# A change to a kernel

A Trainium2 kernel in raw Bass. Each change is traced through the code before it is run; then its result is given, and at the end why.

## The inputs

From the reference program:

~~~python
kernel_name = 'mk_seq_postln_d1_jaxref_r8_d8bcbc'
_drawn_inputs = setup_inputs
def setup_inputs(seed: int=0):
    np.random.seed(seed)
    _w = jnp.asarray
    def _L0_attn_setup():
        import jax, jax.numpy as jnp
        import numpy as np
        NUM_HEADS = 16
        key = jax.random.key(seed)
        ks = jax.random.split(key, 5)
        B, S, D = (2, 256, 128)
        q = jax.random.normal(ks[0], (B, S, D), dtype=jnp.float32)
        k = jax.random.normal(ks[1], (B, S, D), dtype=jnp.float32)
        v = jax.random.normal(ks[2], (B, S, D), dtype=jnp.float32)
        in_w = jax.random.normal(ks[3], (3 * D, D), dtype=jnp.float32) * 0.02
        qkv_bias = jnp.zeros((3 * D,), dtype=jnp.float32)
        out_w = jax.random.normal(ks[4], (D, D), dtype=jnp.float32) * 0.02
        out_b = jnp.zeros((D,), dtype=jnp.float32)
        return {'q': q, 'k': k, 'v': v, 'in_w': in_w, 'qkv_bias': qkv_bias, 'out_w': out_w, 'out_b': out_b}
    _L0_attn_in = _L0_attn_setup()
    def _L0_ffn_setup():
        import jax, jax.numpy as jnp
        import numpy as np
        DIM = 128
        HIDDEN = 384
        SCALE = 1.0 / 127.0
        def _dequant(w_int, dtype):
            return w_int.astype(dtype) * jnp.asarray(SCALE, dtype)
        key = jax.random.key(seed)
        k_x, k_g, k_u, k_d = jax.random.split(key, 4)
        x = jax.random.normal(k_x, (4, 256, DIM), dtype=jnp.float32)
        w_gate = jax.random.randint(k_g, (HIDDEN, DIM), -127, 128, dtype=jnp.int32)
        w_up = jax.random.randint(k_u, (HIDDEN, DIM), -127, 128, dtype=jnp.int32)
        w_down = jax.random.randint(k_d, (DIM, HIDDEN), -127, 128, dtype=jnp.int32)
        return {'x': x, 'w_gate': w_gate, 'w_up': w_up, 'w_down': w_down}
    _L0_ffn_in = _L0_ffn_setup()
    _d = {'L0_attn_q': _L0_attn_in['q'], 'L0_attn_k': _L0_attn_in['k'], 'L0_attn_v': _L0_attn_in['v'], 'L0_attn_in_w': _L0_attn_in['in_w'], 'L0_attn_qkv_bias': _L0_attn_in['qkv_bias'], 'L0_attn_out_w': _L0_attn_in['out_w'], 'L0_attn_out_b': _L0_attn_in['out_b'], 'L0_ffn_w_gate': _L0_ffn_in['w_gate'], 'L0_ffn_w_up': _L0_ffn_in['w_up'], 'L0_ffn_w_down': _L0_ffn_in['w_down']}
    _x0 = _d['L0_attn_q']
    _d['L0_attn_q'] = jax.random.normal(jax.random.fold_in(jax.random.key(seed), 1), (8, 512, 128), dtype=_x0.dtype)
    del _x0
    return _d
def setup_inputs(seed=0):
    import zlib
    import numpy as np
    out = dict(_drawn_inputs(seed))
    spreads = {'L0_attn_qkv_bias': (0.0, 0.1), 'L0_attn_out_b': (0.0, 0.1)}
    factors = {'L0_attn_in_w': 8.0}
    for name, (base, spread) in spreads.items():
        noise = np.random.default_rng([zlib.crc32(name.encode()), seed]).standard_normal(out[name].shape)
        drawn = base * np.exp(spread * noise) if base else spread * noise
        out[name] = jnp.asarray(drawn.astype(out[name].dtype))
    for name, factor in factors.items():
        out[name] = (out[name] * factor).astype(out[name].dtype)
    return out
~~~

## The kernel

This version passes the check below. Parts that the changes do not touch are left out, as marked.

~~~python
from contextlib import ExitStack
import numpy as np
import concourse.bass as bass
from concourse import mybir
ALU = mybir.AluOpType
ACT = mybir.ActivationFunctionType
AX = mybir.AxisListType
F32 = mybir.dt.float32
BF16 = mybir.dt.bfloat16
I32 = mybir.dt.int32
P = 128
H = 16
HD = 8
G = 4
J = H // G
NT = 4
EPS = 1e-5
WEIGHT_SCALE = 1.0 / 127.0
PRODUCTS = 6
ROWS = HD * PRODUCTS
SHIFT_ROW = 96
SCORE_ROWS = 96
BANKS = 3
OROWS = 32
TWO_ONES = float(np.uint32(0x3F803F80).view(np.float32))
def transformer_layer(nc, x, in_w, qkv_bias, out_w, out_b, w_gate, w_up, w_down, out):
    B, S, D = x.shape
    HID = w_gate.shape[0]
    C = HID // P
    assert D == P and S == NT * P and HID == C * P and D == H * HD
    SCALING = float(HD) ** 0.5
    q_scratch = nc.dram_tensor("q_scratch", (B, P, PRODUCTS, S), BF16, kind="Internal").ap()
    k_scratch = nc.dram_tensor("k_scratch", (B, P, PRODUCTS, S), BF16, kind="Internal").ap()
    o_scratch = nc.dram_tensor("o_scratch", (B, H, OROWS, S), F32, kind="Internal").ap()
    r_scratch = nc.dram_tensor("r_scratch", (B, H, S), F32, kind="Internal").ap()
    x_rows = x.rearrange("b (t p) d -> b p t d", p=P)
    out_rows = out.rearrange("b (t p) d -> b p t d", p=P)
    q_stacks = q_scratch.rearrange("b (g j d) c s -> b g (d c) j s", g=G, j=J)
    k_stacks = k_scratch.rearrange("b (g j d) c s -> b g (d c) j s", g=G, j=J)
    with ExitStack() as ctx:
# ... lines 41 to 44 left out
        def sem(name):
            return ctx.enter_context(nc.semaphore(name))
        ident = sb("ident", [P, P])
        in_w_sb = sb("in_w_sb", [P, 3, P])
        out_w_sb = sb("out_w_sb", [P, P])
        w_int = sb("w_int", [P, 3, C, P], I32)
        w_deq = sb("w_deq", [P, 3, C, P])
        wT = sb("wT", [P, 4, P])
        gateT = sb("gateT", [P, C * P])
        upT = sb("upT", [P, C * P])
        downT = sb("downT", [P, C, P])
        bias_col = sb("bias_col", [P, 3])
        bias_q = sb("bias_q", [P, 1])
# ... lines 58 to 63 left out
        xT = sb("xT", [P, S])
        q_full = sb("q_full", [P, S])
        k_full = sb("k_full", [P, S])
        q_rest = sb("q_rest", [P, S])
        k_rest = sb("k_rest", [P, S])
        q_parts = sb("q_parts", [P, 3, S], BF16)
        k_parts = sb("k_parts", [P, 3, S], BF16)
        v_rows = sb("v_rows", [P, NT, P])
        q_stack = sb("q_stack", [P, G, J, S], BF16)
        k_stack = sb("k_stack", [P, G, J, S], BF16)
        v_ones = sb("v_ones", [P, G, NT, J, OROWS])
        neg_max = sb("neg_max", [P, 2, J * NT])
        shift_parts = sb("shift_parts", [J * NT, 2, P], BF16)
        probs = sb("probs", [P, 2, J, S])
        o_raw = sb("o_raw", [P, 2, S])
        oT = sb("oT", [P, S])
        sums = sb("sums", [P, H * S // P])
        recips = sb("recips", [P, H * S // P])
        recip_rows = sb("recip_rows", [P, S])
        oT_norm = sb("oT_norm", [P, S])
# ... lines 84 to 92 left out
        x1T = sb("x1T", [P, S])
        tanh = sb("tanh", [P, S])
        gated = sb("gated", [P, S])
        up_rows = sb("up_rows", [P, S])
        hidden = sb("hidden", [P, C, S])
        result = sb("result", [P, NT, P])
        ps_b = psum("ps_b", [P, BANKS, S])
        ps_a = psum("ps_a", [P, BANKS, S])
# ... lines 101 to 111 stand in the diff
        w_transposed = sem("w_transposed")
        w_ready = sem("w_ready")
        ffn_w_loaded = sem("ffn_w_loaded")
        xT_made = sem("xT_made")
        xT_kept = sem("xT_kept")
        q_made = sem("q_made")
        k_made = sem("k_made")
        q_kept = sem("q_kept")
        k_kept = sem("k_kept")
        q_chain = sem("q_chain")
        k_chain = sem("k_chain")
        v_made = sem("v_made")
        v_kept = sem("v_kept")
        v_filled = sem("v_filled")
        q_stored = sem("q_stored")
        k_stored = sem("k_stored")
        stack_filled = [sem(f"stack_filled{g}") for g in range(G)]
# ... lines 129 to 163 left out
        y2_mv = sem("y2_mv")
        var2_ready = sem("var2_ready")
        rstd2_ready = sem("rstd2_ready")
# ... lines 167 to 172 stand in the diff
            post = not known or i >= 1
            v_ahead = not known or i + 1 <= LAST
            proj = not known or i + 2 <= LAST
            return rest, post, v_ahead, proj
        def since(tile, before):
            if tile >= BANKS or before == 0:
                return BANKS
# ... lines 180 to 185 stand in the diff
            with eng.Fori(2, B - 2) as i:
                batch_round(i)
            batch_round(B - 2)
            batch_round(B - 1)
        block = ctx.enter_context(nc.Block())
        @block.sync
# ... lines 192 to 198 stand in the diff
            def load_x(n):
# ... lines 200 to 222 stand in the diff
                sp.wait_ge(shift_split, 2 * (G * i + ahead) + 2)
                for c in range(2):
                    row = q_stack[SHIFT_ROW + c:SHIFT_ROW + c + 1, g, :, :].rearrange("o j s -> o (j s)")
                    sp.dma_start(row, shift_parts[:, c, :]).then_inc(shift_filled[g], 16)
            def store_o(i, behind):
                g = G - behind
                sp.wait_ge(o_kept, G * i + g + 1)
                sp.dma_start(o_scratch[i, J * g:J * g + J].rearrange("j r s -> (j r) s"), o_raw[:, g % 2, :]
                             ).then_inc(o_stored[g % 2], 16)
            def normalizer(n):
# ... lines 233 to 241 left out
                sp.dma_start(recip_rows[:, :],
                             r_scratch[n].rearrange("h (o s) -> h o s", o=1).to_broadcast([H, HD, S])
                             ).then_inc(recip_loaded, 16)
            def reload_x(n):
                if not isinstance(n, int) or n >= 1:
# ... lines 247 to 249 left out
                sp.wait_ge(result_made, n + 1)
                sp.dma_start(out_rows[n], result[:, :, :]).then_inc(result_stored, 16)
# ... lines 252 to 264 stand in the diff
                    if exists(i, g + 3):
                        if not (isinstance(i, int) and i == 0 and g == 0):
                            sp.wait_ge(b_scored, 16 * (G * i + g))
# ... lines 268 to 274 stand in the diff
                    elif post:
                        store_o(i - 1, 1)
                    if g == 0 and post:
# ... lines 278 to 280 left out
                        store_result(i - 2)
                    if g == 2 and proj:
# ... lines 283 to 288 stand in the diff
            reload_x(LAST)
            store_result(LAST - 1)
            for half in range(2):
                ts = slice(2 * half, 2 * half + 2)
# ... lines 293 to 296 left out
        def _(pe):
            pe.wait_ge(ident_made, 1)
# ... lines 299 to 304 stand in the diff
            def turn_x(n):
                pe.wait_ge(x_loaded, 16 * n + 16)
# ... lines 307 to 321 stand in the diff
                g = ahead % G
                a = 16 * (G * i + ahead) + 4 * t + j
                free = a - since(tile, before) + 1
                if not isinstance(free, int) or free > 0:
                    pe.wait_ge(a_reduced, free)
                pe.matmul(ps_a[:, tile % BANKS, :], q_stack[0:SCORE_ROWS, g, j, t * P:(t + 1) * P],
                          k_stack[0:SCORE_ROWS, g, j, :], start=True, stop=True).then_inc(a_scored, 1)
            def wait_stack(i, ahead):
                pe.wait_ge(stack_filled[ahead % G], 32 * (i + ahead // G) + 32)
            def score_b(i, g, t, j):
                tile = 4 * (NT * g + t) + j
                free = 64 * i + tile - since(tile, 64) + 1
                if not isinstance(free, int) or free > 0:
                    pe.wait_ge(exp_done, free)
                pe.matmul(ps_b[:, tile % BANKS, :], k_stack[:, g, j, t * P:(t + 1) * P], q_stack[:, g, j, :],
                          start=True, stop=True).then_inc(b_scored, 1)
            def weigh_values(i, slot):
                g, t = slot // NT, slot % NT
                pe.wait_ge(exp_done, 4 * (16 * i + slot) + 4)
                if t == 0:
                    pe.wait_ge(v_filled, G * i + g + 1)
                    if not isinstance(i, int) or G * i + g >= 1:
                        pe.wait_ge(o_kept, G * i + g)
                for j in range(J):
                    last = pe.matmul(ps_o[OROWS * j:OROWS * j + OROWS, :], v_ones[:, g, t, j, :],
                                     probs[:, t % 2, j, :], start=(t == 0), stop=(t == NT - 1))
                last.then_inc(pv_done, 1)
            def turn_shift(i, ahead):
                pe.wait_ge(a_reduced, 16 * (G * i + ahead) + 16)
                pe.transpose(ps_m[0:J * NT, 0:P], neg_max[:, ahead % 2, :], ident[:, :]).then_inc(shift_turned, 1)
            def project_out(n):
                pe.wait_ge(o_normed, n + 1)
                for t in range(NT):
                    last = pe.matmul(ps_m[:, t * P:(t + 1) * P], oT_norm[:, t * P:(t + 1) * P], wT[:, 3, :],
                                     start=True, stop=True)
                last.then_inc(out_made, 1)
            def turn_x1(n):
                pe.wait_ge(x1_made, n + 1)
                for t in range(NT):
                    last = pe.transpose(ps_m[:, t * P:(t + 1) * P], x1[:, t, :], ident[:, :])
                last.then_inc(x1T_made, 1)
            def gate(n, c, bank):
                pe.wait_ge(x1T_kept, n + 1)
                pe.matmul(bank, gateT[:, c * P:(c + 1) * P], x1T[:, :], start=True, stop=True
                          ).then_inc(gate_made, 1)
            def up(n, c, bank):
                pe.matmul(bank, upT[:, c * P:(c + 1) * P], x1T[:, :], start=True, stop=True
                          ).then_inc(up_made, 1)
            def down(n, half, bank):
                pe.wait_ge(hidden_done, C * n + C)
                for t in (2 * half, 2 * half + 1):
                    for c in range(C):
                        last = pe.matmul(bank[:, t * P:(t + 1) * P], hidden[:, c, t * P:(t + 1) * P],
# ... lines 375 to 403 stand in the diff
                rest, post, v_ahead, proj = whole(i)
                n = i - 1
                if slot == 0 and rest:
                    split_of(i, 1)
                    down(i - 2, 0, ps_m)
                if slot == 1 and rest:
                    pe.wait_ge(y2_made, 2 * (i - 2) + 1)
                    down(i - 2, 1, ps_m)
                if slot == 2 and v_ahead:
# ... lines 413 to 426 stand in the diff
                    else:
                        split_of(i, 2)
                    project_out(n)
# ... lines 430 to 436 stand in the diff
                if slot == 9 and post:
                    gate(n, 0, ps_m[:, :])
                if slot == 10 and post:
                    pe.wait_ge(gated_done, C * n + 1)
                    up(n, 0, ps_m[:, :])
                if slot == 12 and post:
                    if exists(i, 4):
                        split_of(i, 4)
                    else:
                        pe.wait_ge(up_kept, C * n + 1)
                    gate(n, 1, ps_m[:, :])
                if slot == 13 and post:
                    pe.wait_ge(gated_done, C * n + 2)
                    up(n, 1, ps_m[:, :])
                if slot == 14 and post:
                    pe.wait_ge(up_kept, C * n + 2)
                    gate(n, 2, ps_m[:, :])
                if slot == 15 and post:
                    pe.wait_ge(gated_done, C * n + 3)
# ... lines 456 to 462 stand in the diff
                elif g == 1:
                    if proj:
                        pe.wait_ge(xT_kept, i + 3)
                    elif v_ahead:
                        pe.wait_ge(v_kept, i + 2)
                    else:
                        pe.wait_ge(y2_made, 2 * (i - 1))
                elif g == 2:
                    if proj:
# ... lines 472 to 500 stand in the diff
            rounds(pe, batch_round)
            weigh_values(LAST, G * NT - 1)
            pe.wait_ge(up_kept, C * LAST)
            down(LAST - 1, 0, ps_m)
            pe.wait_ge(y2_made, 2 * (LAST - 1) + 1)
            down(LAST - 1, 1, ps_m)
# ... lines 507 to 510 left out
            for c in range(C):
                gate(LAST, c, ps_b[:, c, :])
                up(LAST, c, ps_a[:, c, :])
            pe.wait_ge(o_kept, G * B)
            for half, bank in enumerate((ps_o, ps_m)):
                down(LAST, half, bank)
        @block.scalar
        def _(act):
            with nc.allow_non_contiguous_dma(reason="a bias per partition, 384 numbers once"):
                act.dma_start(bias_col[:, :], qkv_bias.rearrange("(c p) -> p c", p=P)).then_inc(bias_loaded, 16)
            bias_2d = qkv_bias.rearrange("(a n) -> a n", a=1)
            act.dma_start(v_bias[:, :], bias_2d[:, 2 * P:3 * P].to_broadcast([P, P])).then_inc(bias_loaded, 16)
            act.dma_start(o_bias[:, :], out_b.rearrange("(a n) -> a n", a=1).to_broadcast([P, P])
                          ).then_inc(bias_loaded, 16)
            def keep_weights(w, dst, src):
                act.wait_ge(w_transposed, w + 1)
                act.copy(dst, src).then_inc(w_ready, 1)
            def keep_xT(n):
                act.wait_ge(xT_made, n + 1)
# ... lines 530 to 555 stand in the diff
                if j == 0 and (not isinstance(s, int) or s >= 2):
                    act.wait_ge(pv_done, s - 1)
                act.activation(probs[:, slot % 2, j, :], ps_b[:, (4 * slot + j) % BANKS, :], ACT.Exp
                               ).then_inc(exp_done, 1)
            def keep_o(i, g):
                act.wait_ge(pv_done, NT * (G * i + g) + NT)
                if not isinstance(i, int) or G * i + g >= 2:
                    act.wait_ge(o_stored[g % 2], 16 * (2 * i + g // 2))
                act.copy(o_raw[:, g % 2, :], ps_o[:, :]).then_inc(o_kept, 1)
            def keep_x1T(n):
                act.wait_ge(x1T_made, n + 1)
                act.copy(x1T[:, :], ps_m[:, :]).then_inc(x1T_kept, 1)
            def gate_tanh(n, c):
                act.wait_ge(gate_made, C * n + c + 1)
                if not isinstance(n, int) or C * n + c >= 1:
                    act.wait_ge(gated_done, C * n + c)
                act.activation(tanh[:, :], ps_m[:, :], ACT.Tanh, scale=0.5).then_inc(tanh_done, 1)
            def keep_up(n, c):
                act.wait_ge(up_made, C * n + c + 1)
                if not isinstance(n, int) or C * n + c >= 1:
# ... lines 576 to 594 stand in the diff
                    g, t = slot // NT, slot % NT
                    exponentials(i, slot, 0)
# ... lines 597 to 609 stand in the diff
                        gate_tanh(i - 1, (10, 13, 15).index(slot))
                    if post and slot in (11, 14):
# ... lines 612 to 616 left out
                    elif t == 0 and (not isinstance(i, int) or i > 0):
# ... lines 618 to 623 left out
            for c in range(C):
                act.wait_ge(gate_made, C * LAST + c + 1)
# ... lines 626 to 638 stand in the diff
                dve.wait_ge(chain, 3 * n + 1)
                dve.tensor_copy(parts[:, 1, :], rest[:, :]).then_inc(chain, 1)
                dve.wait_ge(chain, 3 * n + 2)
                dve.tensor_tensor(parts[:, 2, :], rest[:, :], parts[:, 1, :], ALU.subtract).then_inc(chain, 1)
            def maxima(i, ahead, t, j, tile):
                a = 16 * (G * i + ahead) + 4 * t + j
                dve.wait_ge(a_scored, a + 1)
                dve.tensor_reduce(neg_max[:, ahead % 2, NT * j + t:NT * j + t + 1], ps_a[:, tile % BANKS, :],
                                  AX.X, ALU.max, negate=True).then_inc(a_reduced, 1)
            def split_shift(i, ahead):
                u = G * i + ahead
                dve.wait_ge(shift_turned, u + 1)
                if not isinstance(i, int) or u >= 1:
# ... lines 652 to 654 left out
                dve.tensor_copy(shift_parts[:, 0, :], ps_m[0:J * NT, 0:P]).then_inc(shift_split, 1)
                dve.wait_ge(shift_split, 2 * u + 1)
                dve.tensor_tensor(shift_parts[:, 1, :], ps_m[0:J * NT, 0:P], shift_parts[:, 0, :],
                                  ALU.subtract).then_inc(shift_split, 1)
            def reciprocals(n):
                dve.wait_ge(o_loaded, 32 * n + 32)
                if not isinstance(n, int) or n >= 1:
                    dve.wait_ge(recip_stored, 16 * n)
                dve.reciprocal(recips[:, :], sums[:, :]).then_inc(recip_done, 1)
            def moments(y, ts, done):
                for t in ts:
                    last = dve.bn_stats(stats[:, t, :], y[:, t, :])
                last.then_inc(done, 1)
            def aggregate(ts, aggregated):
                for t in ts:
                    last = dve.bn_aggr(mean_var[:, t, :], stats[:, t, :])
                last.then_inc(aggregated, 1)
            def normalize(dst, y, ts, done):
                for t in ts:
                    last = dve.tensor_scalar(dst[:, t, :], y[:, t, :], mean_var[:, t, 0:1], rstd[:, t:t + 1],
                                             ALU.subtract, ALU.mult)
                last.then_inc(done, 1)
            def residual_1(n):
                dve.wait_ge(out_made, n + 1)
                dve.wait_ge(x_bias_added, n + 1)
                dve.tensor_tensor(y1[:, :, :], ps_m[:, :].rearrange("p (t n) -> p t n", t=NT),
                                  x_biased[:, :, :], ALU.add).then_inc(y1_made, 1)
            def gate_product(n, c, t, bank, out):
                dve.wait_ge(tanh_done, C * n + c + 1)
                if not isinstance(n, int) or C * n + c >= 1:
                    dve.wait_ge(hidden_done, C * n + c)
                dve.scalar_tensor_tensor(out=out, in0=t, scalar=1.0, in1=bank, op0=ALU.add, op1=ALU.mult
                                         ).then_inc(gated_done, 1)
            def residual_2(n, half, bank):
                dve.wait_ge(down_made, 2 * n + half + 1)
                ts = slice(2 * half, 2 * half + 2)
                dve.tensor_tensor(y2[:, ts, :], bank[:, 2 * half * P:2 * (half + 1) * P]
                                  .rearrange("p (t n) -> p t n", t=2), x1[:, ts, :], ALU.add
                                  ).then_inc(y2_made, 1)
            def finish_rows(n):
                dve.wait_ge(rstd2_ready, n + 1)
# ... lines 696 to 715 stand in the diff
                        residual_2(i - 2, 1, ps_m)
                        dve.wait_ge(y2_made, 2 * (i - 1))
# ... lines 718 to 721 left out
                    if slot == 6 and post:
                        residual_1(i - 1)
                    if slot == 7 and post:
                        dve.wait_ge(y1_stats, i)
# ... lines 726 to 752 stand in the diff
                residual_2(n, half, ps_m)
            dve.wait_ge(y2_made, 2 * LAST)
# ... lines 755 to 766 left out
            for c in range(C):
                gate_product(LAST, c, probs[:, 0, c, :], ps_b[:, c, :], probs[:, 1, c, :])
# ... lines 769 to 771 left out
                dve.tensor_tensor(hidden[:, c, :], probs[:, 1, c, :], ps_a[:, c, :], ALU.mult
                                  ).then_inc(hidden_done, 1)
            dve.wait_ge(result_stored, 16 * LAST)
            for half, bank in enumerate((ps_o, ps_m)):
                ts = (2 * half, 2 * half + 1)
                residual_2(LAST, half, bank)
# ... lines 778 to 784 left out
        def _(pool):
            pool.memset(ident[:, :], 0.0).then_inc(ident_zero, 1)
# ... lines 787 to 798 stand in the diff
                pool.wait_ge(kept, 2 * n + 2)
                pool.tensor_tensor(rest[:, :], full[:, :], parts[:, 0, :], ALU.subtract).then_inc(chain, 1)
                pool.wait_ge(chain, 3 * n + 1)
                pool.tensor_tensor(parts[:, 1, :], rest[:, :], one[:, :].to_broadcast([P, S]), ALU.mult
                                   ).then_inc(chain, 1)
                pool.wait_ge(chain, 3 * n + 2)
                pool.tensor_tensor(parts[:, 2, :], rest[:, :], parts[:, 1, :], ALU.subtract).then_inc(chain, 1)
            def lay_values(i, ahead):
                g = ahead % G
                cols = slice(J * HD * g, J * HD * (g + 1))
                pool.wait_ge(v_kept, i + ahead // G + 1)
                pool.tensor_tensor(v_ones[:, g, :, :, 0:HD],
                                   v_rows[:, :, cols].rearrange("p t (j d) -> p t j d", j=J),
                                   v_bias[:, cols].rearrange("p (o j d) -> p o j d", o=1, j=J)
                                   .to_broadcast([P, NT, J, HD]), ALU.add).then_inc(v_filled, 1)
            def add_out_bias(n):
                pool.wait_ge(x_reloaded, 16 * n + 16)
                if not isinstance(n, int) or n >= 1:
                    pool.wait_ge(y1_made, n)
                pool.tensor_tensor(x_biased[:, :, :], x_again[:, :, :],
                                   o_bias[:, :].rearrange("p (o n) -> p o n", o=1).to_broadcast([P, NT, P]),
                                   ALU.add).then_inc(x_bias_added, 1)
            def divide_o(n):
                pool.wait_ge(recip_loaded, 16 * n + 16)
                pool.wait_ge(o_loaded, 32 * n + 32)
                if not isinstance(n, int) or n >= 1:
                    pool.wait_ge(out_made, n)
                pool.tensor_tensor(oT_norm[:, :], oT[:, :], recip_rows[:, :], ALU.mult).then_inc(o_normed, 1)
# ... lines 827 to 831 left out
            def multiply_up(n, c):
                pool.wait_ge(gated_done, C * n + c + 1)
                pool.wait_ge(up_kept, C * n + c + 1)
                if c == 0 and (not isinstance(n, int) or n >= 1):
                    pool.wait_ge(down_made, 2 * n)
# ... lines 837 to 842 stand in the diff
                    if g == 0 and rest:
                        multiply_up(i - 2, 2)
                    if exists(i, g + 3):
                        if not (isinstance(i, int) and i == 0 and g == 0):
# ... lines 847 to 850 left out
                    if g == 0 and post:
                        add_out_bias(i - 1)
                    if g == 1:
                        if post:
                            divide_o(i - 1)
                        if proj:
                            split_parts(i + 2, q_full, q_rest, q_parts, q_kept, q_chain)
                        if post:
                            inverse_deviation(i - 1, y1_mv, var1_ready, rstd1_ready)
                    if g == 2 and proj:
                        split_parts(i + 2, k_full, k_rest, k_parts, k_kept, k_chain)
                    if g == 2 and post:
                        multiply_up(i - 1, 0)
                    if g == 3 and post:
# ... lines 865 to 891 left out
~~~

## The check

Each version is built for the chip and then run in the instruction-level simulator with its race detector on. The run must end, and the outputs must be finite and agree with the reference within bounds. A version can fail by a data race, a semaphore race, a deadlock, NaN or inf, wrong values, a read of memory that it has not written, or a refusal by the build. The simulator fills memory that was never written with NaN and refuses most reads of bytes that still belong to an earlier tile.

## Change 1, to the kernel above

~~~diff
--- before.py
+++ after.py
@@ -101,11 +101,13 @@
         ps_o = psum("ps_o", [P, S])
         ps_m = psum("ps_m", [P, S])
         w_loaded = sem("w_loaded")
+        out_w_loaded = sem("out_w_loaded")
         bias_loaded = sem("bias_loaded")
         x_loaded = sem("x_loaded")
         ident_zero = sem("ident_zero")
         ident_made = sem("ident_made")
-        stacks_zero = sem("stacks_zero")
+        stack0_set = sem("stack0_set")
+        stacks_set = sem("stacks_set")
         const_made = sem("const_made")
         bias_q_made = sem("bias_q_made")
         w_scaled = sem("w_scaled")
@@ -167,6 +169,8 @@
         result_made = sem("result_made")
         result_stored = sem("result_stored")
         LAST = B - 1
+        EARLY = 21
+        CATCH_UP = 2 * 16 + 16 * G - EARLY - 16 * G
         def whole(i):
             known = isinstance(i, int)
             rest = not known or i >= 2
@@ -180,6 +184,16 @@
             return min(n for n in range(tile + 1, tile + before + 1) if (before + tile - n) % BANKS == tile % BANKS)
         def exists(i, unit_ahead):
             return not isinstance(i, int) or G * i + unit_ahead < G * B
+        def tiles_of(i, slot, j):
+            if isinstance(i, int) and i == 0:
+                extra = min(max(slot - 3, 0), CATCH_UP)
+                first = EARLY + 4 * slot + j + extra
+                count = 2 if j == J - 1 and 3 <= slot < 3 + CATCH_UP else 1
+                return [(a // 16, a // 4 % 4, a % 4, a) for a in range(first, first + count)]
+            ahead = slot // NT + 2
+            return [(ahead, slot % NT, j, 4 * slot + j)] if exists(i, ahead) else []
+        def turn_slot(i, g):
+            return (3, 7, 10, 14)[g] if isinstance(i, int) and i == 0 else NT * g
         def rounds(eng, batch_round):
             batch_round(0)
             batch_round(1)
@@ -192,7 +206,7 @@
         def _(sp):
             sp.dma_start(x_in[:, :, :], x_rows[0]).then_inc(x_loaded, 16)
             sp.dma_start(in_w_sb[:, :, :], in_w.rearrange("(c p) d -> p c d", p=P)).then_inc(w_loaded, 16)
-            sp.dma_start(out_w_sb[:, :], out_w).then_inc(w_loaded, 16)
+            sp.dma_start(out_w_sb[:, :], out_w).then_inc(out_w_loaded, 16)
             sp.dma_start(w_int[:, 0, :, :], w_gate.rearrange("(c p) d -> p c d", p=P)).then_inc(ffn_w_loaded, 16)
             sp.dma_start(w_int[:, 1, :, :], w_up.rearrange("(c p) d -> p c d", p=P)).then_inc(ffn_w_loaded, 16)
             sp.dma_start(w_int[:, 2, :, :], w_down.rearrange("p (c n) -> p c n", c=C)).then_inc(ffn_w_loaded, 16)
@@ -200,23 +214,34 @@
                 sp.wait_ge(xT_made, n)
                 sp.dma_start(x_in[:, :, :], x_rows[n]).then_inc(x_loaded, 16)
             def store_q(n):
-                sp.wait_ge(q_chain, 3 * n + 3)
-                sp.dma_start(q_scratch[n, :, 0:3, :], q_parts[:, 0:3, :]).then_inc(q_stored, 16)
-                sp.dma_start(q_scratch[n, :, 3:5, :], q_parts[:, 0:2, :]).then_inc(q_stored, 16)
-                sp.dma_start(q_scratch[n, :, 5:6, :], q_parts[:, 0:1, :]).then_inc(q_stored, 16)
+                groups = ((5, 6), (3, 5), (0, 3)) if isinstance(n, int) else ((0, 3), (3, 5), (5, 6))
+                for c, end in groups:
+                    if not isinstance(n, int):
+                        if c == 0:
+                            sp.wait_ge(q_chain, 3 * n + 3)
+                    elif c == 5:
+                        sp.wait_ge(q_kept, 2 * n + 2)
+                    else:
+                        sp.wait_ge(q_chain, 3 * n + end - c)
+                    sp.dma_start(q_scratch[n, :, c:end, :], q_parts[:, 0:end - c, :]).then_inc(q_stored, 16)
             def store_k(n):
-                sp.wait_ge(k_chain, 3 * n + 3)
-                sp.dma_start(k_scratch[n, :, 0:3, :], k_parts[:, 0:1, :].to_broadcast([P, 3, S])
-                             ).then_inc(k_stored, 16)
-                sp.dma_start(k_scratch[n, :, 3:5, :], k_parts[:, 1:2, :].to_broadcast([P, 2, S])
-                             ).then_inc(k_stored, 16)
-                sp.dma_start(k_scratch[n, :, 5:6, :], k_parts[:, 2:3, :]).then_inc(k_stored, 16)
+                for part, c, end in ((0, 0, 3), (1, 3, 5), (2, 5, 6)):
+                    if not isinstance(n, int):
+                        if part == 0:
+                            sp.wait_ge(k_chain, 3 * n + 3)
+                    elif part == 0:
+                        sp.wait_ge(k_kept, 2 * n + 2)
+                    else:
+                        sp.wait_ge(k_chain, 3 * n + 1 + part)
+                    sp.dma_start(k_scratch[n, :, c:end, :],
+                                 k_parts[:, part:part + 1, :].to_broadcast([P, end - c, S])).then_inc(k_stored, 16)
             def fill_stacks(i, ahead):
                 n, g = i + ahead // G, ahead % G
                 if g == 0 or isinstance(i, int):
                     sp.wait_ge(q_stored, 48 * n + 48)
+                sp.dma_start(q_stack[0:ROWS, g, :, :], q_stacks[n, g]).then_inc(stack_filled[g], 16)
+                if g == 0 or isinstance(i, int):
                     sp.wait_ge(k_stored, 48 * n + 48)
-                sp.dma_start(q_stack[0:ROWS, g, :, :], q_stacks[n, g]).then_inc(stack_filled[g], 16)
                 sp.dma_start(k_stack[0:ROWS, g, :, :], k_stacks[n, g]).then_inc(stack_filled[g], 16)
             def fill_shift(i, ahead):
                 g = ahead % G
@@ -252,13 +277,14 @@
             load_x(1)
             store_q(0)
             store_k(0)
-            sp.wait_ge(stacks_zero, 3)
-            for ahead in range(2):
-                fill_stacks(0, ahead)
+            sp.wait_ge(stack0_set, 2)
+            fill_stacks(0, 0)
+            sp.wait_ge(stacks_set, 2)
+            fill_stacks(0, 1)
             fill_stacks(0, 2)
-            fill_shift(0, 0)
             store_q(1)
             store_k(1)
+            fill_shift(0, 0)
             def batch_round(i):
                 rest, post, v_ahead, proj = whole(i)
                 for g in range(G):
@@ -268,7 +294,8 @@
                         fill_stacks(i, g + 3)
                     if g == 0 and proj:
                         load_x(i + 2)
-                    if exists(i, g + 1):
+                    late = turn_slot(i, g) > NT * g
+                    if exists(i, g + 1) and not late:
                         fill_shift(i, g + 1)
                     if g > 0:
                         store_o(i, G - g + 1)
@@ -283,6 +310,8 @@
                         store_q(i + 2)
                     if g == 3 and proj:
                         store_k(i + 2)
+                    if exists(i, g + 1) and late:
+                        fill_shift(i, g + 1)
             rounds(sp, batch_round)
             store_o(LAST, 1)
             normalizer(LAST)
@@ -299,6 +328,8 @@
             def turn_ffn_weights():
                 for w in range(3):
                     pe.wait_ge(w_scaled, w + 1)
+                    if w == 0:
+                        pe.wait_ge(w_ready, 2)
                     for c in range(C):
                         last = pe.transpose(ps_b[:, w, c * P:(c + 1) * P], w_deq[:, w, c, :], ident[:, :])
                     last.then_inc(w_transposed, 1)
@@ -307,15 +338,14 @@
                 for t in range(NT):
                     last = pe.transpose(ps_m[:, t * P:(t + 1) * P], x_in[:, t, :], ident[:, :])
                 last.then_inc(xT_made, 1)
-            def project_q(n):
+            def project_q(n, bank):
                 pe.wait_ge(xT_kept, n + 1)
-                pe.matmul(ps_m[:, :], wT[:, 0, :], xT[:, :], start=True, stop=True).then_inc(q_made, 1)
-            def project_k(n):
-                pe.wait_ge(q_kept, 2 * n + 2)
-                pe.matmul(ps_m[:, :], wT[:, 1, :], xT[:, :], start=True, stop=True).then_inc(k_made, 1)
-            def project_v():
+                pe.matmul(bank, wT[:, 0, :], xT[:, :], start=True, stop=True).then_inc(q_made, 1)
+            def project_k(n, bank):
+                pe.matmul(bank, wT[:, 1, :], xT[:, :], start=True, stop=True).then_inc(k_made, 1)
+            def project_v(bank):
                 for t in range(NT):
-                    last = pe.matmul(ps_m[:, t * P:(t + 1) * P], xT[:, t * P:(t + 1) * P], wT[:, 2, :],
+                    last = pe.matmul(bank[:, t * P:(t + 1) * P], xT[:, t * P:(t + 1) * P], wT[:, 2, :],
                                      start=True, stop=True)
                 last.then_inc(v_made, 1)
             def score_a(i, ahead, t, j, tile, before):
@@ -375,29 +405,32 @@
                                          downT[:, c, :], start=(c == 0), stop=(c == C - 1))
                 last.then_inc(down_made, 1)
             turn_x(0)
-            pe.wait_ge(w_loaded, 32)
-            for c in range(3):
-                pe.transpose(ps_b[:, 0, c * P:(c + 1) * P], in_w_sb[:, c, :], ident[:, :])
-            pe.transpose(ps_b[:, 0, 3 * P:4 * P], out_w_sb[:, :], ident[:, :]).then_inc(w_transposed, 1)
+            pe.wait_ge(w_loaded, 16)
+            for c in range(2):
+                last = pe.transpose(ps_b[:, 0, c * P:(c + 1) * P], in_w_sb[:, c, :], ident[:, :])
+            last.then_inc(w_transposed, 1)
+            pe.wait_ge(out_w_loaded, 16)
+            pe.transpose(ps_b[:, 1, 0:P], in_w_sb[:, 2, :], ident[:, :])
+            pe.transpose(ps_b[:, 1, P:2 * P], out_w_sb[:, :], ident[:, :]).then_inc(w_transposed, 1)
             pe.wait_ge(w_ready, 1)
-            project_q(0)
-            project_k(0)
-            pe.wait_ge(k_kept, 2)
-            project_v()
+            project_q(0, ps_a[:, 0, :])
+            project_k(0, ps_a[:, 1, :])
+            turn_x(1)
+            pe.wait_ge(w_ready, 2)
+            project_v(ps_a[:, 2, :])
+            project_q(1, ps_o[:, :])
+            project_k(1, ps_m[:, :])
             turn_ffn_weights()
             pe.wait_ge(v_kept, 1)
-            turn_x(1)
-            project_q(1)
-            project_k(1)
-            for ahead in range(2):
-                wait_stack(0, ahead)
-                for t in range(NT):
-                    for j in range(J):
-                        score_a(0, ahead, t, j, 16 * ahead + 4 * t + j, 0)
-                if ahead == 0:
+            for a in range(EARLY):
+                if a % 16 == 0:
+                    wait_stack(0, a // 16)
+                score_a(0, a // 16, a // 4 % 4, a % 4, a, 0)
+                if a == 16:
                     pe.wait_ge(k_kept, 4)
                     turn_shift(0, 0)
-            pe.wait_ge(w_ready, 4)
+            pe.wait_ge(w_ready, 5)
+            pe.wait_ge(q_kept, 4)
             def split_of(i, ahead):
                 pe.wait_ge(shift_split, 2 * (G * i + ahead) + 2)
             def misc(i, slot):
@@ -413,14 +446,17 @@
                     if rest:
                         pe.wait_ge(y2_made, 2 * (i - 1))
                     else:
-                        split_of(i, 1)
-                    project_v()
+                        split_of(i, 1 if post else 0)
+                    project_v(ps_m)
                 if slot == 3 and proj:
                     pe.wait_ge(v_kept, i + 2)
+                    if not post:
+                        split_of(i, 1)
                     turn_x(i + 2)
                 if slot == 4 and proj:
-                    split_of(i, 2)
-                    project_q(i + 2)
+                    if post:
+                        split_of(i, 2)
+                    project_q(i + 2, ps_m[:, :])
                 if slot == 5 and post:
                     if proj:
                         pe.wait_ge(q_kept, 2 * (i + 2) + 2)
@@ -430,7 +466,9 @@
                 if slot == 6 and proj:
                     if post:
                         pe.wait_ge(y1_made, i)
-                    project_k(i + 2)
+                    else:
+                        pe.wait_ge(q_kept, 2 * (i + 2) + 2)
+                    project_k(i + 2, ps_m[:, :])
                 if slot == 8 and post:
                     split_of(i, 3)
                     turn_x1(n)
@@ -456,7 +494,14 @@
                     up(n, 2, ps_m[:, :])
             def free_for_shift(i, g):
                 rest, post, v_ahead, proj = whole(i)
-                if g == 0:
+                if not post:
+                    if g == 0:
+                        pe.wait_ge(v_kept, i + 2)
+                    elif g == 1:
+                        pe.wait_ge(k_kept, 2 * (i + 2) + 2)
+                    else:
+                        split_of(i, g)
+                elif g == 0:
                     split_of(i, 0)
                     if rest:
                         pe.wait_ge(up_kept, C * (i - 2) + C)
@@ -472,29 +517,26 @@
                         pe.wait_ge(k_kept, 2 * (i + 2) + 2)
                     else:
                         pe.wait_ge(y1_made, i)
-                elif post:
+                else:
                     pe.wait_ge(up_kept, C * (i - 1) + 1)
-                else:
-                    split_of(i, 3)
             def batch_round(i):
-                before = 2 * 16 if isinstance(i, int) and i == 0 else 64
+                before = {0: 0, 1: 6 * 16}.get(i, 64) if isinstance(i, int) else 64
                 for slot in range(G * NT):
                     g, t = slot // NT, slot % NT
-                    ahead = g + 2
                     if t == 0:
                         pe.wait_ge(shift_filled[g], 32 * i + 32)
-                        if exists(i, ahead):
-                            wait_stack(i, ahead)
                     for j in range(J):
-                        if exists(i, ahead):
-                            score_a(i, ahead, t, j, 4 * slot + j, before)
+                        for ahead, query, head, tile in tiles_of(i, slot, j):
+                            if query == 0 and head == 0:
+                                wait_stack(i, ahead)
+                            score_a(i, ahead, query, head, tile, before)
                         score_b(i, g, t, j)
                         if j == 1:
                             if slot > 0:
                                 weigh_values(i, slot - 1)
                             elif not isinstance(i, int) or i > 0:
                                 weigh_values(i - 1, G * NT - 1)
-                            if t == 0 and exists(i, g + 1):
+                            if slot == turn_slot(i, g) and exists(i, g + 1):
                                 free_for_shift(i, g)
                                 turn_shift(i, g + 1)
                     misc(i, slot)
@@ -530,26 +572,26 @@
                 if not isinstance(n, int) or n >= 1:
                     act.wait_ge(v_made, n)
                 act.copy(xT[:, :], ps_m[:, :]).then_inc(xT_kept, 1)
-            def keep_q(n):
+            def keep_q(n, bank):
                 act.wait_ge(q_made, n + 1)
                 if not isinstance(n, int) or n >= 1:
                     act.wait_ge(q_stored, 48 * n)
-                act.activation(q_full[:, :], ps_m[:, :], ACT.Identity, bias=bias_q[:, :], scale=1.0 / SCALING
+                act.activation(q_full[:, :], bank, ACT.Identity, bias=bias_q[:, :], scale=1.0 / SCALING
                                ).then_inc(q_kept, 1)
-                act.activation(q_parts[:, 0, :], ps_m[:, :], ACT.Identity, bias=bias_q[:, :], scale=1.0 / SCALING
+                act.activation(q_parts[:, 0, :], bank, ACT.Identity, bias=bias_q[:, :], scale=1.0 / SCALING
                                ).then_inc(q_kept, 1)
-            def keep_k(n):
+            def keep_k(n, bank):
                 act.wait_ge(k_made, n + 1)
                 if not isinstance(n, int) or n >= 1:
                     act.wait_ge(k_stored, 48 * n)
-                act.activation(k_full[:, :], ps_m[:, :], ACT.Identity, bias=bias_col[:, 1:2]).then_inc(k_kept, 1)
-                act.activation(k_parts[:, 0, :], ps_m[:, :], ACT.Identity, bias=bias_col[:, 1:2]
+                act.activation(k_full[:, :], bank, ACT.Identity, bias=bias_col[:, 1:2]).then_inc(k_kept, 1)
+                act.activation(k_parts[:, 0, :], bank, ACT.Identity, bias=bias_col[:, 1:2]
                                ).then_inc(k_kept, 1)
-            def keep_v(n):
+            def keep_v(n, bank):
                 act.wait_ge(v_made, n + 1)
                 if not isinstance(n, int) or n >= 1:
                     act.wait_ge(v_filled, G * n)
-                act.copy(v_rows[:, :, :].rearrange("p t n -> p (t n)"), ps_m[:, :]).then_inc(v_kept, 1)
+                act.copy(v_rows[:, :, :].rearrange("p t n -> p (t n)"), bank).then_inc(v_kept, 1)
             def exponentials(i, slot, j):
                 s = 16 * i + slot
                 act.wait_ge(b_scored, 4 * s + j + 1)
@@ -576,19 +618,20 @@
                     act.wait_ge(hidden_done, C * n + c)
                 act.copy(up_rows[:, :], ps_m[:, :]).then_inc(up_kept, 1)
             keep_xT(0)
-            keep_weights(0, wT[:, :, :].rearrange("p c n -> p (c n)"), ps_b[:, 0, :])
+            keep_weights(0, wT[:, 0:2, :].rearrange("p c n -> p (c n)"), ps_b[:, 0, 0:2 * P])
             act.wait_ge(bias_loaded, 48)
             act.mul(bias_q[:, :], bias_col[:, 0:1], 1.0 / SCALING).then_inc(bias_q_made, 1)
+            keep_weights(1, wT[:, 2:4, :].rearrange("p c n -> p (c n)"), ps_b[:, 1, 0:2 * P])
             act.wait_ge(bias_q_made, 1)
-            keep_q(0)
-            keep_k(0)
-            keep_v(0)
-            keep_weights(1, gateT[:, :], ps_b[:, 0, 0:C * P])
-            keep_weights(2, upT[:, :], ps_b[:, 1, 0:C * P])
-            keep_weights(3, downT[:, :, :].rearrange("p c n -> p (c n)"), ps_b[:, 2, 0:C * P])
+            keep_q(0, ps_a[:, 0, :])
+            keep_k(0, ps_a[:, 1, :])
+            keep_v(0, ps_a[:, 2, :])
             keep_xT(1)
-            keep_q(1)
-            keep_k(1)
+            keep_q(1, ps_o[:, :])
+            keep_k(1, ps_m[:, :])
+            keep_weights(2, gateT[:, :], ps_b[:, 0, 0:C * P])
+            keep_weights(3, upT[:, :], ps_b[:, 1, 0:C * P])
+            keep_weights(4, downT[:, :, :].rearrange("p c n -> p (c n)"), ps_b[:, 2, 0:C * P])
             def batch_round(i):
                 rest, post, v_ahead, proj = whole(i)
                 for slot in range(G * NT):
@@ -597,13 +640,13 @@
                     if rest and slot == 0:
                         keep_up(i - 2, 2)
                     if v_ahead and slot == 3:
-                        keep_v(i + 1)
+                        keep_v(i + 1, ps_m[:, :])
                     if proj and slot == 4:
                         keep_xT(i + 2)
                     if proj and slot == 5:
-                        keep_q(i + 2)
+                        keep_q(i + 2, ps_m[:, :])
                     if proj and slot == 7:
-                        keep_k(i + 2)
+                        keep_k(i + 2, ps_m[:, :])
                     if post and slot == 9:
                         keep_x1T(i - 1)
                     if post and slot in (10, 13, 15):
@@ -626,13 +669,9 @@
                 act.activation(probs[:, 0, c, :], ps_b[:, c, :], ACT.Tanh, scale=0.5).then_inc(tanh_done, 1)
         @block.vector
         def _(dve):
-            words = [t[:, :, :, :].rearrange("p g j s -> p (g j s)").bitcast(F32) for t in (q_stack, k_stack)]
-            dve.memset(words[0], 0.0).then_inc(stacks_zero, 1)
-            dve.memset(words[1][96:128], TWO_ONES).then_inc(stacks_zero, 1)
-            dve.wait_ge(ffn_w_loaded, 48)
-            for w, scale in enumerate((WEIGHT_SCALE, WEIGHT_SCALE, 0.5 * WEIGHT_SCALE)):
-                dve.tensor_scalar(w_deq[:, w, :, :], w_int[:, w, :, :], scale, None, ALU.mult
-                                  ).then_inc(w_scaled, 1)
+            dve.memset(q_stack[:, 0, :, :].rearrange("p j s -> p (j s)").bitcast(F32), 0.0).then_inc(stack0_set, 1)
+            dve.memset(k_stack[:, 0, :, :].rearrange("p j s -> p (j s)").bitcast(F32), TWO_ONES
+                       ).then_inc(stack0_set, 1)
             def split_parts(n, full, rest, parts, kept, chain):
                 dve.wait_ge(kept, 2 * n + 2)
                 dve.tensor_tensor(rest[:, :], full[:, :], parts[:, 0, :], ALU.subtract).then_inc(chain, 1)
@@ -696,20 +735,23 @@
                 if not isinstance(n, int) or n >= 1:
                     dve.wait_ge(result_stored, 16 * n)
                 normalize(result, y2, range(NT), result_made)
-            for n in range(2):
-                split_parts(n, q_full, q_rest, q_parts, q_kept, q_chain)
-                split_parts(n, k_full, k_rest, k_parts, k_kept, k_chain)
-            for ahead in range(2):
-                for t in range(NT):
-                    for j in range(J):
-                        maxima(0, ahead, t, j, 16 * ahead + 4 * t + j)
-                if ahead == 0:
+            split_parts(0, q_full, q_rest, q_parts, q_kept, q_chain)
+            split_parts(0, k_full, k_rest, k_parts, k_kept, k_chain)
+            dve.wait_ge(ffn_w_loaded, 48)
+            for w, scale in enumerate((WEIGHT_SCALE, WEIGHT_SCALE, 0.5 * WEIGHT_SCALE)):
+                dve.tensor_scalar(w_deq[:, w, :, :], w_int[:, w, :, :], scale, None, ALU.mult
+                                  ).then_inc(w_scaled, 1)
+            for a in range(EARLY):
+                maxima(0, a // 16, a // 4 % 4, a % 4, a)
+                if a == 16:
                     split_shift(0, 0)
             def batch_round(i):
                 rest, post, v_ahead, proj = whole(i)
                 for slot in range(G * NT):
                     g, t = slot // NT, slot % NT
-                    ahead = g + 2
+                    def take(j):
+                        for ahead, query, head, tile in tiles_of(i, slot, j):
+                            maxima(i, ahead, query, head, tile)
                     if slot == 1 and rest:
                         residual_2(i - 2, 0, ps_m)
                     if slot == 2 and rest:
@@ -726,27 +768,23 @@
                     if slot == 8 and post:
                         dve.wait_ge(rstd1_ready, i)
                         normalize(x1, y1, range(NT), x1_made)
-                    if exists(i, ahead):
-                        maxima(i, ahead, t, 0, 4 * slot)
+                    take(0)
                     if slot == 2 and rest:
                         aggregate(range(NT), y2_mv)
                     if slot == 7 and post:
                         aggregate(range(NT), y1_mv)
-                    if exists(i, ahead):
-                        maxima(i, ahead, t, 1, 4 * slot + 1)
-                    if t == 0 and exists(i, g + 1):
+                    take(1)
+                    if slot == turn_slot(i, g) and exists(i, g + 1):
                         split_shift(i, g + 1)
                     if slot == 2 and post:
                         reciprocals(i - 1)
                     if slot in (10, 13, 15) and post:
                         gate_product(i - 1, (10, 13, 15).index(slot), tanh[:, :], ps_m[:, :], gated[:, :])
-                    if exists(i, ahead):
-                        maxima(i, ahead, t, 2, 4 * slot + 2)
+                    take(2)
                     if slot == 6 and post:
                         dve.wait_ge(y1_made, i)
                         moments(y1, range(NT), y1_stats)
-                    if exists(i, ahead):
-                        maxima(i, ahead, t, 3, 4 * slot + 3)
+                    take(3)
             rounds(dve, batch_round)
             n = LAST - 1
             for half in range(2):
@@ -787,12 +825,13 @@
             pool.wait_ge(ident_zero, 1)
             pool.affine_select(out=ident[:, :], in_=ident[:, :], compare_op=ALU.not_equal, fill=1.0, base=0,
                                pattern=[[-1, P]], channel_multiplier=1).then_inc(ident_made, 1)
-            pool.memset(k_stack[0:96, :, :, :].rearrange("p g j s -> p (g j s)").bitcast(F32), 0.0
-                        ).then_inc(stacks_zero, 1)
             pool.memset(v_ones[:, :, :, :, :], 1.0).then_inc(const_made, 1)
             pool.memset(minus_half[:, :], -0.5).then_inc(const_made, 1)
             pool.memset(eps[:, :], EPS).then_inc(const_made, 1)
             pool.memset(one[:, :], 1.0).then_inc(const_made, 1)
+            for stack, word in ((q_stack, 0.0), (k_stack, TWO_ONES)):
+                pool.memset(stack[:, 1:G, :, :].rearrange("p g j s -> p (g j s)").bitcast(F32), word
+                            ).then_inc(stacks_set, 1)
             pool.wait_ge(const_made, 4)
             pool.wait_ge(bias_loaded, 48)
             def split_parts(n, full, rest, parts, kept, chain):
@@ -837,6 +876,8 @@
                 pool.tensor_tensor(hidden[:, c, :], gated[:, :], up_rows[:, :], ALU.mult).then_inc(hidden_done, 1)
             for ahead in range(3):
                 lay_values(0, ahead)
+            split_parts(1, q_full, q_rest, q_parts, q_kept, q_chain)
+            split_parts(1, k_full, k_rest, k_parts, k_kept, k_chain)
             def batch_round(i):
                 rest, post, v_ahead, proj = whole(i)
                 for g in range(G):
~~~

### Trace

1. Hunks in order.
- Semaphores: `out_w_loaded`, `stack0_set`, `stacks_set` added; `stacks_zero` removed.
- `EARLY`, `CATCH_UP`, `tiles_of`, `turn_slot`: new schedule for the a-scores and shift turns of round 0.
- SP: `out_w` load gets its own semaphore; `store_q`/`store_k` store part by part; `fill_stacks` issues q before waiting for k; prologue reordered; `fill_shift` late in round 0.
- PE: bank arguments; weight turns split over `ps_b` banks 0 and 1; batch 0 projects into `ps_a`, batch 1 into `ps_o` and `ps_m`; 21 early tiles; guards in `misc` and `free_for_shift`; `before` 0/96/64.
- ACT: banks passed; five `keep_weights`.
- DVE: memsets of stack 0 only; splits of batch 0 only; `take`.
- Pool: memsets of stacks 1..3; splits of batch 1.

2. Weights. PE increments `w_transposed` twice, then three times in `turn_ffn_weights`: 5. ACT's `keep_weights(w)` for 0..4 waits 1..5, and PE's final `w_ready` wait is 5. Bank 0 holds q,k columns and goes to `wT[:, 0:2]`; bank 1 holds v,out and goes to `wT[:, 2:4]`. The FFN turns overwrite banks 0 and 1 only after `pe.wait_ge(w_ready, 2)`. `project_v` reads `wT[:, 2]` after the same value. `out_w_sb` is read after `out_w_loaded` 16. Closed.

3. PE prologue on `ps_m` and `xT`. `turn_x(1)` writes `ps_m` after `xT_kept` 1. Could `keep_xT(1)` overwrite `xT` before `project_v` of batch 0 reads it? It waits `v_made` 1, so no. `project_q(1, ps_o)` waits `xT_kept` 2, which also frees `ps_m` for `project_k(1, ps_m)`. No circle: ACT's order keep_q(0), keep_k(0), keep_v(0), keep_xT(1), keep_q(1), keep_k(1) matches PE's except that PE issues `turn_x(1)` before `project_v`, and neither of these waits for keep_v(0) or keep_xT(1).

4. First users of the borrowed banks. Tile 0 writes `ps_a` bank 0 after `wait_stack(0, 0)`; that DMA followed `q_stored` 48 and `k_stored` 48, whose stores waited `q_kept` 2 and `k_kept` 2. Bank 2 is protected by `pe.wait_ge(v_kept, 1)`. `ps_o` is next written by `weigh_values`, after `pe.wait_ge(q_kept, 4)`. `ps_m` is next written by `turn_shift(0, 0)`, after `k_kept` 4. All four borrowers are released.

5. Stores. The chain goes 3n+1 (rest), 3n+2 (part 1), 3n+3 (part 2). Group (5,6) reads part 0 after `q_kept` 2n+2; (3,5) reads parts 0,1 after 3n+2; (0,3) after 3n+3. For k, parts 1 and 2 wait 3n+2 and 3n+3. Sources match the old rows.

6. Can Pool's increments for batch 1 meet a wait meant for DVE's batch 0, or overwrite `q_rest` early? Pool waits `q_kept` 4; ACT's `keep_q(1)` first waits `q_stored` 48, whose last store was issued after `q_chain` 3. That puts all DVE increments and reads first. The k side goes through `k_stored` 48 and `k_chain` 3 likewise.

7. Stack contents. k rows 48..95 now hold bf16 ones rather than zeros. Does this change a score? q rows 48..95 and 98..127 are zero in every group, from DVE (group 0) and Pool (groups 1..3), so each product is 0 × 1. Rows 96,97 take the shift parts times one, as before. `fill_stacks(0, 0)` follows `stack0_set` 2 and the others follow `stacks_set` 2. Pool memsets are in SBUF, which is legal.

8. Tile arithmetic. `CATCH_UP` = 32 + 64 - 21 - 64 = 11. Slot 0: 21..24; slot 2: 29..32; slot 3: 33..37 (two at j=3); slot 4 starts at 21+16+1 = 38; slot 13 ends 86,87; slot 14 starts 21+56+11 = 88; slot 15 ends at 95. Nothing skipped or repeated, 96 tiles in all. Round 1 starts at global a = 16*(4+2) = 96, where ahead 2 starts.

9. Banks. Before 0 makes `since` return 3, so tile a waits `a_reduced` a-2, exactly its bank's previous reader. In round 1, before 96 is divisible by 3: tile 0 finds n=3 and waits 94, and tile 93 was in bank 0. Round 2 with 64: tile 0 finds n=1 and waits a; the previous tile 63 is bank 0. Tiles 1 and 2 find n=4, old tiles 61 and 62. Round 7 runs only aheads 2 and 3. DVE uses the same `tiles_of`.

10. `neg_max` parity and turns. Turn slots 3, 7, 10, 14 need reductions 32, 48, 64, 80; tiles scored before those slots reach 32, 52, 67, 87. Does a new group overwrite a half before its turn? Tile 32 (ahead 2) comes after `split_shift(0, 0)`; tile 48 comes in slot 6, after the turn in slot 3; tile 64 in slot 9, after 7; tile 80 in slot 12, after 10; tile 96 after 14. DVE's `split_shift` waits `shift_turned` between, so each holds. PE turns after j=1 and DVE splits after `take(1)`: matching points.

11. Stack refills. Tile 64 needs `fill_stacks(0, 4)`, which waits `b_scored` 16 (end of slot 3). Tile 80 in slot 12 needs `fill_stacks(0, 5)`, `b_scored` 32 (end of slot 7). SP reaches it after the late `fill_shift(0, 2)`, whose split is in slot 7. PE needs that shift in slot 8. At g=2, the stores ahead of `fill_shift(0, 3)` need batch 2's q split by Pool after ACT's slot 5, and shift 3 is consumed in slot 12. At g=3, batch 2's k comes from slot 7, and `fill_shift(0, 4)` from slot 14, consumed in round 1. SP never waits for work behind its own later DMA.

12. `ps_m` in round 0. Slot 2 `project_v` after `shift_split` 2. Slot 3 turn waits `v_kept` 2; ACT reaches `keep_v(1)` after `exponentials(0, 3, 0)`, already fed, and needs `v_filled` 4, which Pool's `lay_values` gives. `turn_x(2)` waits `shift_split` 4. `project_q(2)` waits `xT_kept` 3. `project_k(2)` waits `q_kept` 6, now in `misc`. Slot 7 turn waits `k_kept` 6; slot 10 waits `shift_split` 6; slot 14 waits 8. For later rounds, `project_k` follows `y1_made` i, and slot 5 already waited for `q_kept`. No writer meets a pending reader.

13. Early shift. At a=16 PE scores tile 16 (needs 14 reduced), then turns after 16 reductions. DVE reduces 16, then splits. Tile 17 waits 15. `fill_shift(0, 0)` now sits behind `store_q(1)` and `store_k(1)`, which need Pool's splits, which need ACT's `keep_q(1)` and `keep_k(1)`; none needs shift 0. The code of `split_shift`'s own reuse wait is left out, but SP issues the shift fills in group order, each before the next split needs it.

14. Weighing. Riskiest is the borrowing of `ps_o`/`ps_a` and the round-0 catch-up; `pe.wait_ge(q_kept, 4)`, `pe.wait_ge(v_kept, 1)` and the exact count to 95 close them. No fault found; the forecast is that the version passes.

Verdict before the run: it passes the check (chance of passing: 88 in 100).

### Result

The version passed the check.

## Why change 1 passed

A near version failed with a semaphore race:

~~~text
SemaphoreRace: PE (I-524) waits for semaphore $100 w_loaded >= 16, which can be met by SP (I-53) (incremented it to 16) and also by SP (I-54) (incremented it to 32): on hardware the wait may pass after either.
~~~

From that version to this one (the hunks that bear on the fault; 3 others are left out):

~~~diff
--- before.py
+++ after.py
@@ -102,9 +102,11 @@
         ps_m = psum("ps_m", [P, S])
         w_loaded = sem("w_loaded")
+        out_w_loaded = sem("out_w_loaded")
         bias_loaded = sem("bias_loaded")
         x_loaded = sem("x_loaded")
         ident_zero = sem("ident_zero")
         ident_made = sem("ident_made")
-        stacks_zero = sem("stacks_zero")
+        stack0_set = sem("stack0_set")
+        stacks_set = sem("stacks_set")
         const_made = sem("const_made")
         bias_q_made = sem("bias_q_made")
@@ -205,5 +207,5 @@
             sp.dma_start(x_in[:, :, :], x_rows[0]).then_inc(x_loaded, 16)
             sp.dma_start(in_w_sb[:, :, :], in_w.rearrange("(c p) d -> p c d", p=P)).then_inc(w_loaded, 16)
-            sp.dma_start(out_w_sb[:, :], out_w).then_inc(w_loaded, 16)
+            sp.dma_start(out_w_sb[:, :], out_w).then_inc(out_w_loaded, 16)
             sp.dma_start(w_int[:, 0, :, :], w_gate.rearrange("(c p) d -> p c d", p=P)).then_inc(ffn_w_loaded, 16)
             sp.dma_start(w_int[:, 1, :, :], w_up.rearrange("(c p) d -> p c d", p=P)).then_inc(ffn_w_loaded, 16)
@@ -408,5 +410,5 @@
                 last = pe.transpose(ps_b[:, 0, c * P:(c + 1) * P], in_w_sb[:, c, :], ident[:, :])
             last.then_inc(w_transposed, 1)
-            pe.wait_ge(w_loaded, 32)
+            pe.wait_ge(out_w_loaded, 16)
             pe.transpose(ps_b[:, 1, 0:P], in_w_sb[:, 2, :], ident[:, :])
             pe.transpose(ps_b[:, 1, P:2 * P], out_w_sb[:, :], ident[:, :]).then_inc(w_transposed, 1)
~~~

The easiest place to break is PE's first weight turn. `pe.wait_ge(w_loaded, 16)` must mean that `in_w_sb` has landed, while the `out_w_sb` load is already in flight behind it. It holds because `sp.dma_start(out_w_sb[:, :], out_w).then_inc(out_w_loaded, 16)` has its own semaphore. Only the `in_w_sb` load now raises `w_loaded`, so 16 has one meaning, and `pe.wait_ge(out_w_loaded, 16)` covers the second operand.

In the near version both loads raised `w_loaded`. The message names that wait and both SP increments, I-53 to 16 and I-54 to 32. The Trainium skill's DMA page gives the rule: a DMA's increments arrive engine by engine, and a later DMA's early completions can fill the count of an earlier one, so a wait can pass on partly landed data. The kernel before the change shared `w_loaded` safely, because PE waited only for the full total, `pe.wait_ge(w_loaded, 32)`; splitting that wait made a partial count matter.

For the stack memsets, `stack0_set` is raised only by DVE and `stacks_set` only by Pool, and each wait asks for the full total of 2. This run shows no fault there.

On a chip. No chip run of this version is shown, and a pass in the simulator leaves that open.

The trace in hindsight. The forecast was right. Step 2 came nearest: it notes that `out_w_sb` is read after `out_w_loaded` 16. It never asks which DMA can bring `w_loaded` to 16, the question on which the near version's run stopped, so the main risk was closed only in passing. Step 7 names DVE and Pool as the writers of the stacks and quotes the new stack semaphores, but does not ask whether each wait counts all the increments of its semaphore. Recounted: the tiles of step 8 (21 to 95, `CATCH_UP` 11), the bank waits of step 9 (94 for tile 0 of round 1) and the turn thresholds of step 10 all hold. Step 13 rested in part on left-out lines of `split_shift`; the pass settles that doubt for the simulator only.

To carry over. When a wait for the total of two DMAs is split so that work starts after the first, check that the first DMA has a semaphore that no other DMA increments, unless that increment is ordered after the wait or after the first DMA's own increments.
